# A change to a kernel

A Trainium2 kernel in Tile for eight cores. Each change is traced through the code before it is run; then its result is given, and at the end why.

## The inputs

From the reference program:

~~~python
kernel_name = 'mk_recurrent_d1_jaxref_r2_4894c2'
_drawn_inputs = setup_float32
def setup_float32(seed: int=0):
    np.random.seed(seed)
    _w = jnp.asarray
    def _L0_attn_setup():
        import jax, jax.numpy as jnp
        import numpy as np
        LN_EPS = 1e-05
        key = jax.random.key(0)
        ks = jax.random.split(key, 5)
        B, S, E, H = (4, 512, 512, 16)
        sd = E ** (-0.5)
        return {'x': jax.random.normal(ks[0], (B, S, E), jnp.float32), 'Wq': jax.random.normal(ks[1], (E, E), jnp.float32) * sd, 'Wk': jax.random.normal(ks[2], (E, E), jnp.float32) * sd, 'Wv': jax.random.normal(ks[3], (E, E), jnp.float32) * sd, 'bias_table': jax.random.normal(ks[4], (2 * S - 1, H), jnp.float32) * 0.02, 'ln_gamma': jnp.ones((E,), jnp.float32), 'ln_beta': jnp.zeros((E,), jnp.float32)}
    _L0_attn_in = _L0_attn_setup()
    def _L0_ffn_setup():
        import jax, jax.numpy as jnp
        import numpy as np
        import math
        BETA = 0.9
        THRESHOLD = 1.0
        NUM_STEPS = 5
        ALPHA = 2.0
        @jax.custom_vjp
        def spike_fn(u):
            return (u > 0).astype(u.dtype)
        def _spike_fwd(u):
            return (spike_fn(u), u)
        def _spike_bwd(u, g):
            s = jnp.pi / 2.0 * ALPHA * u
            return (g * (ALPHA / 2.0) / (1.0 + s * s),)
        spike_fn.defvjp(_spike_fwd, _spike_bwd)
        key = jax.random.key(0)
        k1, k2, k3 = jax.random.split(key, 3)
        n_embd = 512
        x = jax.random.normal(k1, (4, 1024, n_embd), dtype=jnp.float32)
        W_fc = jax.random.normal(k2, (4 * n_embd, n_embd), dtype=jnp.float32) / math.sqrt(n_embd)
        W_proj = jax.random.normal(k3, (n_embd, 4 * n_embd), dtype=jnp.float32) / math.sqrt(4 * n_embd)
        return {'x': x, 'W_fc': W_fc, 'W_proj': W_proj}
    _L0_ffn_in = _L0_ffn_setup()
    _d = {'L0_attn_x': _L0_attn_in['x'], 'L0_attn_Wq': _L0_attn_in['Wq'], 'L0_attn_Wk': _L0_attn_in['Wk'], 'L0_attn_Wv': _L0_attn_in['Wv'], 'L0_attn_bias_table': _L0_attn_in['bias_table'], 'L0_attn_ln_gamma': _L0_attn_in['ln_gamma'], 'L0_attn_ln_beta': _L0_attn_in['ln_beta'], 'L0_ffn_W_fc': _L0_ffn_in['W_fc'], 'L0_ffn_W_proj': _L0_ffn_in['W_proj']}
    _x0 = _d['L0_attn_x']
    _d['L0_attn_x'] = jax.random.normal(jax.random.fold_in(jax.random.key(0), 1), (8, 1024, 512), dtype=_x0.dtype)
    del _x0
    return _d
def setup_float32(seed=0):
    import zlib
    import numpy as np
    out = dict(_drawn_inputs(seed))
    spreads = {'L0_attn_ln_gamma': (1.0, 0.2), 'L0_attn_ln_beta': (0.0, 0.1)}
    factors = {'L0_attn_Wq': 6.036, 'L0_attn_Wk': 5.863}
    for name, (base, spread) in spreads.items():
        noise = np.random.default_rng([zlib.crc32(name.encode()), seed]).standard_normal(out[name].shape)
        drawn = base * np.exp(spread * noise) if base else spread * noise
        out[name] = jnp.asarray(drawn.astype(out[name].dtype))
    for name, factor in factors.items():
        out[name] = (out[name] * factor).astype(out[name].dtype)
    return out
def setup_inputs():
    return {k: jnp.asarray(v).astype(jnp.bfloat16) for k, v in setup_float32(0).items()}
~~~

## The kernel

This version passes the check below.

~~~python
import numpy as np
import concourse.bass as bass
import concourse.tile as tile
from concourse import mybir
from concourse.masks import make_identity
BF = mybir.dt.bfloat16
F32 = mybir.dt.float32
AF = mybir.ActivationFunctionType
ALU = mybir.AluOpType
PSUM = bass.MemoryType.PSUM
DRAM = bass.MemoryType.DRAM
S, E, H, D, F = 1024, 512, 16, 32, 2048
NB, EK, FT = 8, 4, 16
SCALE = E ** -0.5
LN_EPS = 1e-5
SHIFT = 4.0
XW = 1152
TABW = 1280
def input_shard_spec():
    return {"L0_attn_x": (("core_a", "core_b", "hbm"), None, None)}
def _spike_count(y):
    mem = np.float32(0.0)
    count = 0
    for _ in range(5):
        reset = np.float32(1.0) if mem - np.float32(1.0) > 0 else np.float32(0.0)
        mem = np.float32(np.float32(np.float32(0.9) * mem) + y) - reset
        count += int(mem - np.float32(1.0) > 0)
    return count
def _spike_thresholds():
    found = []
    for k in range(1, 6):
        lo, hi = np.float32(0.0), np.float32(2.0)
        while np.nextafter(lo, hi) < hi:
            mid = np.float32((lo + hi) / np.float32(2.0))
            if _spike_count(mid) >= k:
                hi = mid
            else:
                lo = mid
        found.append(float(lo))
    return found
def kernel(tc, ins, outs):
    nc = tc.nc
    out = outs[0]
    x_in = ins["L0_attn_x"]
    groups = [list(range(8))]
    thresholds = _spike_thresholds()
    levels = [(k / 5.0) / (1.0 + np.exp(-k / 5.0)) for k in range(1, 6)]
    import contextlib
    with contextlib.ExitStack() as stack:
        pool = lambda name, bufs, **kw: stack.enter_context(tc.tile_pool(name=name, bufs=bufs, **kw))
        const = pool("const", 1)
        raw_pool = pool("raw", 2)
        small = pool("small", 8)
        work = pool("work", 2)
        ppool = pool("p", 18)
        xtoep = pool("xtoep", 2)
        hpool = pool("h", 1)
        gat = pool("gat", 2)
        dram = pool("dram", 1, space=DRAM)
        sc_pool = pool("sc", 2, space=PSUM)
        misc_pool = pool("misc", 2, space=PSUM)
        pv_pool = pool("pv", 2, space=PSUM)
        def misc(shape, dt=F32):
            return misc_pool.tile(shape, dt, name="misc", tag="misc")
        ident = const.tile([128, 128], BF, name="ident")
        make_identity(nc, ident[:])
        negone = const.tile([128, 128], BF, name="negone")
        nc.vector.memset(negone[:], -1.0)
        blk = const.tile([128, 128], BF, name="blk")
        nc.vector.memset(blk[:], 0.0)
        for j in range(4):
            nc.vector.memset(blk[32 * j:32 * j + 32, 32 * j:32 * j + 32], 1.0)
        expo = const.tile([128, 1], F32, name="expo")
        nc.gpsimd.memset(expo[:], 0.5)
        nexpo = const.tile([128, 1], F32, name="nexpo")
        nc.gpsimd.memset(nexpo[:], -0.5)
        x_sb = const.tile([128, NB, E], BF, name="x_sb")
        for t in range(NB):
            nc.sync.dma_start(out=x_sb[:, t, :], in_=x_in[0, t * 128:(t + 1) * 128, :])
        def load_raw(w, rows, cols, r0):
            a = rows // 128
            r = raw_pool.tile([128, a, cols], BF, name="raw", tag="raw")
            nc.sync.dma_start(out=r[:], in_=w[r0:r0 + rows, :].rearrange("(a p) c -> p a c", p=128))
            return r
        xnT = const.tile([128, EK, S], BF, name="xnT")
        xnR = hpool.tile([128, EK, S], BF, name="xnR", tag="hT")
        def norm_stats(src):
            st = small.tile([128, 6], F32, name="st", tag="st")
            nc.vector.bn_stats(st[:], src)
            mv = small.tile([128, 2], F32, name="mv", tag="mv")
            nc.vector.bn_aggr(mv[:], st[:])
            rstd = small.tile([128, 1], F32, name="rstd", tag="rstd")
            nc.gpsimd.tensor_scalar(rstd[:], mv[:, 1:2], LN_EPS, None, op0=ALU.add)
            nc.gpsimd.tensor_tensor(rstd[:], rstd[:], nexpo[:], op=ALU.pow)
            return mv, rstd
        for t in range(NB):
            mv, rstd = norm_stats(x_sb[:, t, :])
            xn = work.tile([128, E], BF, name="xn", tag="xn")
            nc.vector.tensor_scalar(xn[:], x_sb[:, t, :], mv[:, 0:1], rstd[:], op0=ALU.subtract, op1=ALU.mult)
            ps = misc([128, EK, 128], BF)
            for e in range(EK):
                nc.tensor.transpose(ps[:, e, :], xn[:, e * 128:(e + 1) * 128], ident[:])
            nc.scalar.copy(xnT[:, :, t * 128:(t + 1) * 128], ps[:])
            for e in range(EK):
                nc.vector.tensor_copy(xnR[:, e, t * 128:(t + 1) * 128], ps[:, e, ::-1])
        WT = {}
        def transpose_qkv(nm, engine):
            w = ins["L0_attn_W" + nm]
            r = load_raw(w, 512, 512, 0)
            if nm == "q":
                wt = const.tile([128, EK, 512], BF, name="wqT")
            else:
                if "kv" not in WT:
                    WT["kv"] = gat.tile([128, 2, EK, 512], BF, name="wkvT", tag="every")
                wt = WT["kv"][:, 0 if nm == "k" else 1]
            WT[nm] = wt
            for a in range(4):
                ps = misc([128, EK, 128], BF)
                for e in range(EK):
                    nc.tensor.transpose(ps[:, e, :], r[:, a, e * 128:(e + 1) * 128], ident[:])
                engine(wt[:, :, a * 128:(a + 1) * 128], ps[:])
        transpose_qkv("k", nc.vector.tensor_copy)
        transpose_qkv("q", nc.vector.tensor_copy)
        transpose_qkv("v", nc.vector.tensor_copy)
        kT = const.tile([128, 4, S], BF, name="kT")
        qT = const.tile([128, 4, S], BF, name="qT")
        kvar = const.tile([128, 4], F32, name="kvar")
        SH = {}
        def proj_k(g):
            for c in range(2):
                ps = misc([128, 512])
                for e in range(EK):
                    nc.tensor.matmul(ps[:], WT["k"][:, e, g * 128:(g + 1) * 128], xnR[:, e, c * 512:(c + 1) * 512],
                                     start=e == 0, stop=e == EK - 1)
                nc.vector.tensor_copy(kT[:, g, c * 512:(c + 1) * 512], ps[:])
            ksq = work.tile([128, S], BF, name="ksq", tag="ksq", bufs=1)
            nc.vector.tensor_tensor(ksq[:], kT[:, g, :], kT[:, g, :], op=ALU.mult)
            ps = misc([128, 512])
            for c in range(2):
                nc.tensor.matmul(ps[:], blk[:], ksq[:, c * 512:(c + 1) * 512], start=c == 0, stop=c == 1)
            nc.vector.tensor_reduce(kvar[:, g:g + 1], ps[:], axis=mybir.AxisListType.X, op=ALU.add)
            nc.vector.tensor_scalar(kvar[:, g:g + 1], kvar[:, g:g + 1], SHIFT * SHIFT / (D * S), None, op0=ALU.mult)
        def proj_q(g, hf):
            cols = slice(hf * 512, hf * 512 + 512)
            ps = misc([128, 512])
            for e in range(EK):
                nc.tensor.matmul(ps[:], WT["q"][:, e, g * 128:(g + 1) * 128], xnT[:, e, cols],
                                 start=e == 0, stop=e == EK - 1)
            nc.vector.tensor_copy(qT[:, g, cols], ps[:])
            qsq = work.tile([128, 512], BF, name="qsq", tag="qsq", bufs=1)
            nc.vector.tensor_tensor(qsq[:], qT[:, g, cols], qT[:, g, cols], op=ALU.mult)
            ps2 = misc([128, 512])
            nc.tensor.matmul(ps2[:], blk[:], qsq[:], start=True, stop=True)
            msq = work.tile([128, 512], F32, name="msq", tag="msq", bufs=1)
            nc.vector.tensor_scalar(msq[:], ps2[:], kvar[:, g:g + 1], None, op0=ALU.mult)
            sh = work.tile([128, 512], BF, name="shift", tag="shift", bufs=4)
            SH[(g, hf)] = sh
            nc.gpsimd.tensor_tensor(sh[:], msq[:], expo[:].broadcast_to([128, 512]), op=ALU.pow)
        V1 = const.tile([128, NB, H, 34], BF, name="V1")
        nc.gpsimd.memset(V1[:, :, :, 32:33], 1.0)
        def proj_v(tb):
            ps = misc([128, 512])
            for e in range(EK):
                nc.tensor.matmul(ps[:], xnR[:, e, tb * 128:(tb + 1) * 128], WT["v"][:, e, :],
                                 start=e == 0, stop=e == EK - 1)
            nc.vector.tensor_copy(V1[:, tb, :, 0:32], ps[:].rearrange("p (h d) -> p h d", d=32))
        VP = []
        def prefix_v():
            Vp = gat.tile([128, NB - 1, E], BF, name="Vp", tag="every")
            VP.append(Vp)
            acc = work.tile([128, E], F32, name="vacc", tag="vacc", bufs=1)
            for i in range(7):
                v = V1[:, i, :, 0:32]
                av = acc[:].rearrange("p (h d) -> p h d", d=32)
                if i == 0:
                    nc.gpsimd.tensor_copy(av, v)
                else:
                    nc.gpsimd.tensor_tensor(av, av, v, op=ALU.add)
                nc.gpsimd.tensor_copy(Vp[:, i, :], acc[:])
        tabd = dram.tile([H, TABW], BF, name="tabd")
        def table():
            rows = 2 * 512 - 1
            tab = work.tile([128, 8, H], BF, name="tab", tag="tab", bufs=1)
            nc.scalar.dma_start(out=tab[:, 0:7, :], in_=ins["L0_attn_bias_table"][0:896, :].rearrange("(a p) h -> p a h", p=128))
            nc.scalar.dma_start(out=tab[0:127, 7, :], in_=ins["L0_attn_bias_table"][896:rows, :])
            ps = misc([128, 8, 128], BF)
            for a in range(8):
                n = 128 if a < 7 else 127
                nc.tensor.transpose(ps[0:H, a, 0:n], tab[0:n, a, :], ident[0:n, 0:n])
            tabT = work.tile([H, TABW], BF, name="tabT", tag="tabT", bufs=1)
            flat = ps[0:H].rearrange("p a c -> p (a c)")
            nc.vector.tensor_copy(tabT[:, 0:rows], flat[:, 0:rows])
            nc.vector.tensor_copy(tabT[:, rows:TABW], flat[:, rows - 1:rows].broadcast_to([H, TABW - rows]))
            nc.scalar.dma_start(out=tabd[:], in_=tabT[:])
        o_sb = const.tile([128, NB, E], BF, name="o_sb")
        started = set()
        def bias_pair(pr):
            ps = misc([128, NB, 2, 32])
            for jj in range(2):
                h = pr * 2 + jj
                xt = xtoep.tile([128, XW], BF, name="xt", tag="xt")
                src = bass.AP(tabd.tensor, tabd.offset + h * TABW, [[1, 128], [1, XW]])
                nc.sync.dma_start(out=xt[:], in_=src)
                for dd in range(0, -8, -1):
                    nb = NB + dd
                    nc.tensor.matmul(ps[:, 0:nb, jj, :], xt[:, (dd + 7) * 128:(dd + 8) * 128], V1[:, -dd:NB, h, 0:32],
                                     start=dd == 0, stop=False)
                nc.tensor.matmul(ps[:, 1:NB, jj, :], xt[:, 1024:1152], VP[0][:, :, h * 32:h * 32 + 32], start=False, stop=True)
            for hf in range(2):
                ov = o_sb[:, hf * 4:hf * 4 + 4, pr * 64:pr * 64 + 64]
                src = ps[:, hf * 4:hf * 4 + 4].rearrange("p s j d -> p s (j d)")
                if (pr, hf) in started:
                    nc.vector.tensor_tensor(ov, ov, src, op=ALU.add)
                else:
                    nc.vector.tensor_copy(ov, src)
                started.add((pr, hf))
        P = {}
        def burst(u, tb):
            hf, g = divmod(u, 4)
            pp = [ppool.tile([128, 2, 512], BF, name="p", tag="p") for _ in range(2)]
            P[(u, tb)] = pp
            sc = [sc_pool.tile([128, 2, 512], F32, name="sc", tag="sc") for _ in range(2)]
            for j in range(4):
                r = slice(32 * j, 32 * j + 32)
                nc.tensor.matmul(sc[j // 2][:, j % 2, :], kT[r, g, tb * 128:(tb + 1) * 128], qT[r, g, hf * 512:hf * 512 + 512],
                                 start=True, stop=False, tile_position=(32 * j, 0))
            for j in range(4):
                r = slice(32 * j, 32 * j + 1)
                nc.tensor.matmul(sc[j // 2][:, j % 2, :], negone[r, :], SH[(g, hf)][r, :],
                                 start=False, stop=True, tile_position=(32 * j, 0))
            for i in range(2):
                nc.scalar.activation(pp[i][:], sc[i][:], AF.Exp, scale=SCALE)
        rsum = const.tile([128, 2, H, 4], F32, name="rsum")
        def pv(u, i):
            hf, g = divmod(u, 4)
            ps = pv_pool.tile([128, 2, 4, 33], F32, name="pv", tag="pv")
            for jj in range(2):
                j = 2 * i + jj
                h = g * 4 + j
                for sb in range(4):
                    for tb in range(NB):
                        nc.tensor.matmul(ps[:, jj, sb, :], P[(u, tb)][i][:, jj, sb * 128:(sb + 1) * 128], V1[:, tb, h, 0:33],
                                         start=tb == 0, stop=tb == NB - 1)
            h0 = g * 4 + 2 * i
            rs = rsum[:, hf, h0:h0 + 2, :]
            nc.vector.tensor_copy(rs, ps[:, :, :, 32])
            rcp = small.tile([128, 2, 4], F32, name="rcp", tag="rcp")
            nc.vector.reciprocal(rcp[:], rs)
            rb = rcp[:].unsqueeze(3).broadcast_to([128, 2, 4, 32])
            ov = o_sb[:, hf * 4:hf * 4 + 4, h0 * 32:h0 * 32 + 64].rearrange("p s (j d) -> p j s d", j=2)
            if (h0 // 2, hf) in started:
                tmp = work.tile([128, 2, 4, 32], F32, name="tmp", tag="tmp")
                nc.vector.tensor_tensor(tmp[:], ps[:, :, :, 0:32], rb, op=ALU.mult)
                nc.gpsimd.tensor_tensor(ov, ov, tmp[:], op=ALU.add)
            else:
                nc.vector.tensor_tensor(ov, ps[:, :, :, 0:32], rb, op=ALU.mult)
            started.add((h0 // 2, hf))
        wfcT = const.tile([128, EK, F], BF, name="wfcT")
        wpT = const.tile([128, FT, E], BF, name="wpT")
        def transpose_fc(q):
            r = load_raw(ins["L0_ffn_W_fc"], 512, 512, q * 512)
            for a in range(4):
                ps = misc([128, EK, 128], BF)
                for e in range(EK):
                    nc.tensor.transpose(ps[:, e, :], r[:, a, e * 128:(e + 1) * 128], ident[:])
                ft = q * 4 + a
                nc.vector.tensor_copy(wfcT[:, :, ft * 128:(ft + 1) * 128], ps[:])
        def transpose_proj(a):
            r = load_raw(ins["L0_ffn_W_proj"], 128, F, a * 128)
            for f4 in range(4):
                ps = misc([128, 4, 128], BF)
                for i in range(4):
                    ft = f4 * 4 + i
                    nc.tensor.transpose(ps[:, i, :], r[:, 0, ft * 128:(ft + 1) * 128], ident[:])
                nc.vector.tensor_copy(wpT[:, f4 * 4:f4 * 4 + 4, a * 128:(a + 1) * 128], ps[:])
        hT = {}
        def fc(hf, ft):
            if ft == 0:
                hT[hf] = hpool.tile([128, FT, 512], BF, name="hT", tag="hT")
            ps = misc([128, 512])
            for e in range(EK):
                nc.tensor.matmul(ps[:], wfcT[:, e, ft * 128:(ft + 1) * 128], xnT[:, e, hf * 512:hf * 512 + 512],
                                 start=e == 0, stop=e == EK - 1)
            u = work.tile([128, 512], BF, name="u", tag="u")
            nc.vector.tensor_scalar(u[:], ps[:], 0.0, None, op0=ALU.max)
            nc.gpsimd.tensor_tensor(hT[hf][:, ft, :], u[:], u[:], op=ALU.mult)
        g_sb = const.tile([128, NB, E], BF, name="g_sb")
        def proj(hf, tt):
            ps = misc([128, 512])
            for ft in range(FT):
                nc.tensor.matmul(ps[:], hT[hf][:, ft, tt * 128:(tt + 1) * 128], wpT[:, ft, :],
                                 start=ft == 0, stop=ft == FT - 1)
            y = work.tile([128, 512], F32, name="y", tag="y")
            nc.vector.tensor_copy(y[:], ps[:])
            gt = g_sb[:, hf * 4 + tt, :]
            nc.vector.tensor_scalar(gt, y[:], thresholds[0], float(levels[0]), op0=ALU.is_gt, op1=ALU.mult)
            for k in range(1, 5):
                lv = work.tile([128, 512], BF, name="lv", tag="lv")
                nc.vector.tensor_scalar(lv[:], y[:], thresholds[k], float(levels[k]), op0=ALU.is_gt, op1=ALU.mult)
                nc.vector.tensor_tensor(gt, gt, lv[:], op=ALU.max)
        gamma = const.tile([128, E], BF, name="gamma")
        beta = const.tile([128, E], BF, name="beta")
        for t, nm in ((gamma, "gamma"), (beta, "beta")):
            p = ins["L0_attn_ln_" + nm]
            nc.scalar.dma_start(out=t[:], in_=p[:].unsqueeze(0).broadcast_to([128, E]))
        attended = set()
        projected = []
        def try_finish():
            while projected and projected[0][0] in attended:
                hf, tt = projected.pop(0)
                finish_tile(hf * 4 + tt)
        def finish_tile(sb):
            fin = gat.tile([128, E], BF, name="fin", tag="fin")
            every = gat.tile([128, 8, E], BF, name="every", tag="every")
            mv, rstd = norm_stats(o_sb[:, sb, :])
            z = work.tile([128, E], BF, name="z", tag="z")
            nc.vector.tensor_scalar(z[:], o_sb[:, sb, :], mv[:, 0:1], rstd[:], op0=ALU.subtract, op1=ALU.mult)
            nc.vector.tensor_tensor(z[:], z[:], gamma[:], op=ALU.mult)
            nc.vector.tensor_tensor(z[:], z[:], beta[:], op=ALU.add)
            nc.vector.tensor_tensor(z[:], z[:], g_sb[:, sb, :], op=ALU.mult)
            nc.vector.tensor_tensor(fin[:], z[:], x_sb[:, sb, :], op=ALU.add)
            with tc.collective(replica_groups=groups, shared_outs=[every[:]], sems=1) as cc:
                (recv,) = cc.sems
                inc = cc.remote_dma_broadcast_einops(every[:], fin[:], remote_sem=recv, repeat="R p e -> S p R e")
                cc.wait_inc(recv, inc, acquire=[every[:]])
            nc.sync.dma_start(out=out[:, sb * 128:(sb + 1) * 128, :].rearrange("r p e -> p r e"), in_=every[:])
        proj_k(0)
        proj_q(0, 0)
        table()
        filler = []
        def add(cost, fn, *a, by=99):
            filler.append((cost, fn, a, by))
        for tb in range(NB):
            add(1.05, proj_v, tb, by=1)
        for g in range(1, 4):
            add(2.5, proj_k, g, by=g)
            add(1.3, proj_q, g, 0, by=g)
        add(0.0, prefix_v)
        for pr in range(8):
            add(1.4, bias_pair, pr, by=pr // 2 + 2)
        for q in range(4):
            add(1.1, transpose_fc, q)
            for ft in range(q * 4, q * 4 + 4):
                add(1.05, fc, 0, ft)
        for a in range(4):
            add(1.1, transpose_proj, a)
        for tt in range(4):
            add(4.2, proj, 0, tt)
        for ft in range(FT):
            add(1.05, fc, 1, ft)
        for tt in range(4):
            add(4.2, proj, 1, tt)
        late = [(1.3, proj_q, (g, 1), 4 + g) for g in range(4)]
        total = sum(f[0] for f in filler) + 5.2
        credit = 0.0
        def emit(i=0):
            nonlocal credit
            c, fn, a, by = filler.pop(i)
            credit -= c
            fn(*a)
            if fn is proj:
                projected.append(a)
            try_finish()
        for u in range(8):
            while any(f[3] <= u for f in filler):
                emit(next(i for i, f in enumerate(filler) if f[3] <= u))
            if u >= 4:
                pass
            for tb in range(NB):
                burst(u, tb)
                if u > 0 and tb in (0, 1):
                    pv(u - 1, tb)
                    if u == 4 and tb == 1:
                        attended.add(0)
                if tb == 4 and u >= 3 and late:
                    filler.insert(0, late.pop(0))
                credit += total / 64.0
                while filler and credit >= filler[0][0]:
                    emit()
        pv(7, 0)
        pv(7, 1)
        while filler:
            emit()
        attended.add(1)
        try_finish()
~~~

## The check

Each version is built for the chip and then run in the instruction-level simulator with its race detector on. The run must end, and the outputs must be finite and agree with the reference within bounds. A version can fail by a data race, a semaphore race, a deadlock, NaN or inf, wrong values, a read of memory that it has not written, or a refusal by the build. The simulator fills memory that was never written with NaN and refuses most reads of bytes that still belong to an earlier tile. Tile gives a tile its slot at its first write; tiles of one tag take their slots in the order in which the code first writes them, while other ready work may be reordered; a deadlock over slots is found when the kernel is built.

## Change 1, to the kernel above

~~~diff
--- before.py
+++ after.py
@@ -1,3 +1,4 @@
+import contextlib
 import numpy as np
 import concourse.bass as bass
 import concourse.tile as tile
@@ -5,6 +6,7 @@
 from concourse.masks import make_identity
 BF = mybir.dt.bfloat16
 F32 = mybir.dt.float32
+I32 = mybir.dt.int32
 AF = mybir.ActivationFunctionType
 ALU = mybir.AluOpType
 PSUM = bass.MemoryType.PSUM
@@ -14,10 +16,19 @@
 SCALE = E ** -0.5
 LN_EPS = 1e-5
 SHIFT = 4.0
+SUM_LO, SUM_HI = 1e-30, 1e30
 XW = 1152
 TABW = 1280
+MESH = ("core_a", "core_b", "hbm")
 def input_shard_spec():
-    return {"L0_attn_x": (("core_a", "core_b", "hbm"), None, None)}
+    return {
+        "L0_attn_x": (MESH, None, None),
+        "L0_attn_Wq": (("core_a", "core_b"), "hbm"),
+        "L0_attn_Wk": (("core_a", "core_b"), "hbm"),
+        "L0_attn_Wv": (("core_a", "core_b"), "hbm"),
+        "L0_ffn_W_fc": (MESH, None),
+        "L0_ffn_W_proj": (None, MESH),
+    }
 def _spike_count(y):
     mem = np.float32(0.0)
     count = 0
@@ -45,83 +56,88 @@
     groups = [list(range(8))]
     thresholds = _spike_thresholds()
     levels = [(k / 5.0) / (1.0 + np.exp(-k / 5.0)) for k in range(1, 6)]
-    import contextlib
     with contextlib.ExitStack() as stack:
         pool = lambda name, bufs, **kw: stack.enter_context(tc.tile_pool(name=name, bufs=bufs, **kw))
         const = pool("const", 1)
-        raw_pool = pool("raw", 2)
         small = pool("small", 8)
         work = pool("work", 2)
-        ppool = pool("p", 18)
+        ppool = pool("p", 25)
         xtoep = pool("xtoep", 2)
-        hpool = pool("h", 1)
         gat = pool("gat", 2)
         dram = pool("dram", 1, space=DRAM)
-        sc_pool = pool("sc", 2, space=PSUM)
+        sc_pool = pool("sc", 3, space=PSUM)
         misc_pool = pool("misc", 2, space=PSUM)
-        pv_pool = pool("pv", 2, space=PSUM)
         def misc(shape, dt=F32):
             return misc_pool.tile(shape, dt, name="misc", tag="misc")
+        x_sb = const.tile([128, NB, E], BF, name="x_sb")
+        wsh = ppool.tile([128, 3, 256], BF, name="wsh", tag="p")
+        for i, nm in enumerate("kqv"):
+            nc.scalar.dma_start(out=wsh[:, i, :], in_=ins["L0_attn_W" + nm][:, :])
+        for t in range(NB):
+            nc.sync.dma_start(out=x_sb[:, t, :], in_=x_in[0, t * 128:(t + 1) * 128, :])
+        tab = work.tile([128, 8, H], BF, name="tab", tag="tab", bufs=1)
+        rows = 2 * 512 - 1
+        nc.scalar.dma_start(out=tab[:, 0:7, :], in_=ins["L0_attn_bias_table"][0:896, :].rearrange("(a p) h -> p a h", p=128))
+        nc.scalar.dma_start(out=tab[0:127, 7, :], in_=ins["L0_attn_bias_table"][896:rows, :])
+        fsh = ppool.tile([128, 2, 512], BF, name="fsh", tag="p")
+        nc.scalar.dma_start(out=fsh[:], in_=ins["L0_ffn_W_fc"][:, :].rearrange("(i p) c -> p i c", p=128))
+        psh = ppool.tile([128, 4, 256], BF, name="psh", tag="p")
+        nc.scalar.dma_start(out=psh[:], in_=ins["L0_ffn_W_proj"][:, :].rearrange("(a p) c -> p a c", p=128))
+        gamma = const.tile([128, E], BF, name="gamma")
+        beta = const.tile([128, E], BF, name="beta")
+        for t, nm in ((gamma, "gamma"), (beta, "beta")):
+            nc.scalar.dma_start(out=t[:], in_=ins["L0_attn_ln_" + nm][:].unsqueeze(0).broadcast_to([128, E]))
         ident = const.tile([128, 128], BF, name="ident")
         make_identity(nc, ident[:])
+        flip = const.tile([128, 128], BF, name="flip")
+        nc.vector.tensor_copy(flip[:], ident[:, ::-1])
         negone = const.tile([128, 128], BF, name="negone")
         nc.vector.memset(negone[:], -1.0)
         blk = const.tile([128, 128], BF, name="blk")
         nc.vector.memset(blk[:], 0.0)
         for j in range(4):
             nc.vector.memset(blk[32 * j:32 * j + 32, 32 * j:32 * j + 32], 1.0)
-        expo = const.tile([128, 1], F32, name="expo")
-        nc.gpsimd.memset(expo[:], 0.5)
-        nexpo = const.tile([128, 1], F32, name="nexpo")
-        nc.gpsimd.memset(nexpo[:], -0.5)
-        x_sb = const.tile([128, NB, E], BF, name="x_sb")
-        for t in range(NB):
-            nc.sync.dma_start(out=x_sb[:, t, :], in_=x_in[0, t * 128:(t + 1) * 128, :])
-        def load_raw(w, rows, cols, r0):
-            a = rows // 128
-            r = raw_pool.tile([128, a, cols], BF, name="raw", tag="raw")
-            nc.sync.dma_start(out=r[:], in_=w[r0:r0 + rows, :].rearrange("(a p) c -> p a c", p=128))
-            return r
+        onecol = const.tile([128, 1], BF, name="onecol")
+        nc.vector.memset(onecol[:], 1.0)
+        def gather(dst, src):
+            with tc.collective(replica_groups=groups, shared_outs=[dst[:]], sems=1) as cc:
+                (recv,) = cc.sems
+                inc = cc.remote_dma_broadcast_einops(dst[:], src, remote_sem=recv, repeat="R p f -> S p R f")
+                cc.wait_inc(recv, inc, acquire=[dst[:]])
+        wq_all = gat.tile([128, 8, 768], BF, name="wq_all", tag="big")
+        wmine = ppool.tile([128, 3, 2, 128], BF, name="wmine", tag="p")
+        ps = misc([128, 3, 2, 128], BF)
+        for i in range(3):
+            for j in range(2):
+                nc.tensor.transpose(ps[:, i, j, :], wsh[:, i, j * 128:(j + 1) * 128], ident[:])
+        nc.vector.tensor_copy(wmine[:], ps[:])
+        gather(wq_all, wmine[:].rearrange("p i j c -> p (i j c)"))
+        wview = wq_all[:].rearrange("p (a b) (i j c) -> p a b i j c", b=2, i=3, j=2)
+        def wqkv(nm, g, e):
+            return wview[:, g, e // 2, "kqv".index(nm), e % 2, :]
         xnT = const.tile([128, EK, S], BF, name="xnT")
-        xnR = hpool.tile([128, EK, S], BF, name="xnR", tag="hT")
+        xnR = [ppool.tile([128, 2, 512], BF, name="xnR", tag="p") for _ in range(EK)]
         def norm_stats(src):
             st = small.tile([128, 6], F32, name="st", tag="st")
             nc.vector.bn_stats(st[:], src)
             mv = small.tile([128, 2], F32, name="mv", tag="mv")
             nc.vector.bn_aggr(mv[:], st[:])
             rstd = small.tile([128, 1], F32, name="rstd", tag="rstd")
-            nc.gpsimd.tensor_scalar(rstd[:], mv[:, 1:2], LN_EPS, None, op0=ALU.add)
-            nc.gpsimd.tensor_tensor(rstd[:], rstd[:], nexpo[:], op=ALU.pow)
+            nc.vector.tensor_scalar(rstd[:], mv[:, 1:2], LN_EPS, -0.5, op0=ALU.add, op1=ALU.pow)
             return mv, rstd
         for t in range(NB):
             mv, rstd = norm_stats(x_sb[:, t, :])
             xn = work.tile([128, E], BF, name="xn", tag="xn")
             nc.vector.tensor_scalar(xn[:], x_sb[:, t, :], mv[:, 0:1], rstd[:], op0=ALU.subtract, op1=ALU.mult)
+            ps = sc_pool.tile([128, EK, 128], F32, name="xr", tag="sc")
+            for e in range(EK):
+                nc.tensor.matmul(ps[:, e, :], xn[:, e * 128:(e + 1) * 128], flip[:], start=e == 0, stop=e == EK - 1)
+            for e in range(EK):
+                nc.scalar.copy(xnR[e][:, t // 4, (t % 4) * 128:(t % 4 + 1) * 128], ps[:, e, :])
             ps = misc([128, EK, 128], BF)
             for e in range(EK):
                 nc.tensor.transpose(ps[:, e, :], xn[:, e * 128:(e + 1) * 128], ident[:])
             nc.scalar.copy(xnT[:, :, t * 128:(t + 1) * 128], ps[:])
-            for e in range(EK):
-                nc.vector.tensor_copy(xnR[:, e, t * 128:(t + 1) * 128], ps[:, e, ::-1])
-        WT = {}
-        def transpose_qkv(nm, engine):
-            w = ins["L0_attn_W" + nm]
-            r = load_raw(w, 512, 512, 0)
-            if nm == "q":
-                wt = const.tile([128, EK, 512], BF, name="wqT")
-            else:
-                if "kv" not in WT:
-                    WT["kv"] = gat.tile([128, 2, EK, 512], BF, name="wkvT", tag="every")
-                wt = WT["kv"][:, 0 if nm == "k" else 1]
-            WT[nm] = wt
-            for a in range(4):
-                ps = misc([128, EK, 128], BF)
-                for e in range(EK):
-                    nc.tensor.transpose(ps[:, e, :], r[:, a, e * 128:(e + 1) * 128], ident[:])
-                engine(wt[:, :, a * 128:(a + 1) * 128], ps[:])
-        transpose_qkv("k", nc.vector.tensor_copy)
-        transpose_qkv("q", nc.vector.tensor_copy)
-        transpose_qkv("v", nc.vector.tensor_copy)
         kT = const.tile([128, 4, S], BF, name="kT")
         qT = const.tile([128, 4, S], BF, name="qT")
         kvar = const.tile([128, 4], F32, name="kvar")
@@ -130,43 +146,40 @@
             for c in range(2):
                 ps = misc([128, 512])
                 for e in range(EK):
-                    nc.tensor.matmul(ps[:], WT["k"][:, e, g * 128:(g + 1) * 128], xnR[:, e, c * 512:(c + 1) * 512],
-                                     start=e == 0, stop=e == EK - 1)
+                    nc.tensor.matmul(ps[:], wqkv("k", g, e), xnR[e][:, c, :], start=e == 0, stop=e == EK - 1)
                 nc.vector.tensor_copy(kT[:, g, c * 512:(c + 1) * 512], ps[:])
-            ksq = work.tile([128, S], BF, name="ksq", tag="ksq", bufs=1)
-            nc.vector.tensor_tensor(ksq[:], kT[:, g, :], kT[:, g, :], op=ALU.mult)
-            ps = misc([128, 512])
-            for c in range(2):
-                nc.tensor.matmul(ps[:], blk[:], ksq[:, c * 512:(c + 1) * 512], start=c == 0, stop=c == 1)
-            nc.vector.tensor_reduce(kvar[:, g:g + 1], ps[:], axis=mybir.AxisListType.X, op=ALU.add)
-            nc.vector.tensor_scalar(kvar[:, g:g + 1], kvar[:, g:g + 1], SHIFT * SHIFT / (D * S), None, op0=ALU.mult)
+            junk = work.tile([128, S], BF, name="ksq", tag="ksq", bufs=1)
+            ss = small.tile([128, 1], F32, name="ss", tag="ss")
+            nc.scalar.activation(junk[:], kT[:, g, :], AF.Square, accum_out=ss[:])
+            ssb = small.tile([128, 1], BF, name="ssb", tag="ssb")
+            nc.vector.tensor_copy(ssb[:], ss[:])
+            ps = misc([128, 1])
+            nc.tensor.matmul(ps[:], blk[:], ssb[:], start=True, stop=True)
+            nc.vector.tensor_scalar(kvar[:, g:g + 1], ps[:], SHIFT * SHIFT / (D * S), None, op0=ALU.mult)
         def proj_q(g, hf):
             cols = slice(hf * 512, hf * 512 + 512)
             ps = misc([128, 512])
             for e in range(EK):
-                nc.tensor.matmul(ps[:], WT["q"][:, e, g * 128:(g + 1) * 128], xnT[:, e, cols],
-                                 start=e == 0, stop=e == EK - 1)
+                nc.tensor.matmul(ps[:], wqkv("q", g, e), xnT[:, e, cols], start=e == 0, stop=e == EK - 1)
             nc.vector.tensor_copy(qT[:, g, cols], ps[:])
             qsq = work.tile([128, 512], BF, name="qsq", tag="qsq", bufs=1)
             nc.vector.tensor_tensor(qsq[:], qT[:, g, cols], qT[:, g, cols], op=ALU.mult)
             ps2 = misc([128, 512])
             nc.tensor.matmul(ps2[:], blk[:], qsq[:], start=True, stop=True)
-            msq = work.tile([128, 512], F32, name="msq", tag="msq", bufs=1)
-            nc.vector.tensor_scalar(msq[:], ps2[:], kvar[:, g:g + 1], None, op0=ALU.mult)
-            sh = work.tile([128, 512], BF, name="shift", tag="shift", bufs=4)
+            sh = work.tile([128, 512], BF, name="shift", tag="shift", bufs=5)
             SH[(g, hf)] = sh
-            nc.gpsimd.tensor_tensor(sh[:], msq[:], expo[:].broadcast_to([128, 512]), op=ALU.pow)
+            nc.vector.tensor_scalar(sh[:], ps2[:], kvar[:, g:g + 1], 0.5, op0=ALU.mult, op1=ALU.pow)
         V1 = const.tile([128, NB, H, 34], BF, name="V1")
         nc.gpsimd.memset(V1[:, :, :, 32:33], 1.0)
         def proj_v(tb):
             ps = misc([128, 512])
             for e in range(EK):
-                nc.tensor.matmul(ps[:], xnR[:, e, tb * 128:(tb + 1) * 128], WT["v"][:, e, :],
-                                 start=e == 0, stop=e == EK - 1)
+                nc.tensor.matmul(ps[:].rearrange("p (a c) -> p a c", a=4), xnR[e][:, tb // 4, (tb % 4) * 128:(tb % 4 + 1) * 128],
+                                 wview[:, :, e // 2, 2, e % 2, :], start=e == 0, stop=e == EK - 1)
             nc.vector.tensor_copy(V1[:, tb, :, 0:32], ps[:].rearrange("p (h d) -> p h d", d=32))
         VP = []
         def prefix_v():
-            Vp = gat.tile([128, NB - 1, E], BF, name="Vp", tag="every")
+            Vp = gat.tile([128, NB - 1, E], BF, name="Vp", tag="big")
             VP.append(Vp)
             acc = work.tile([128, E], F32, name="vacc", tag="vacc", bufs=1)
             for i in range(7):
@@ -179,10 +192,6 @@
                 nc.gpsimd.tensor_copy(Vp[:, i, :], acc[:])
         tabd = dram.tile([H, TABW], BF, name="tabd")
         def table():
-            rows = 2 * 512 - 1
-            tab = work.tile([128, 8, H], BF, name="tab", tag="tab", bufs=1)
-            nc.scalar.dma_start(out=tab[:, 0:7, :], in_=ins["L0_attn_bias_table"][0:896, :].rearrange("(a p) h -> p a h", p=128))
-            nc.scalar.dma_start(out=tab[0:127, 7, :], in_=ins["L0_attn_bias_table"][896:rows, :])
             ps = misc([128, 8, 128], BF)
             for a in range(8):
                 n = 128 if a < 7 else 127
@@ -191,9 +200,27 @@
             flat = ps[0:H].rearrange("p a c -> p (a c)")
             nc.vector.tensor_copy(tabT[:, 0:rows], flat[:, 0:rows])
             nc.vector.tensor_copy(tabT[:, rows:TABW], flat[:, rows - 1:rows].broadcast_to([H, TABW - rows]))
-            nc.scalar.dma_start(out=tabd[:], in_=tabT[:])
+            nc.sync.dma_start(out=tabd[:], in_=tabT[:])
+        wfcT = const.tile([128, 8, EK * 256], BF, name="wfcT")
+        wpT = const.tile([128, 8, 2 * E], BF, name="wpT")
+        def share_fc():
+            mine = ppool.tile([128, EK, 2, 128], BF, name="fmine", tag="p")
+            for i in range(2):
+                ps = misc([128, EK, 128], BF)
+                for e in range(EK):
+                    nc.tensor.transpose(ps[:, e, :], fsh[:, i, e * 128:(e + 1) * 128], ident[:])
+                nc.vector.tensor_copy(mine[:, :, i, :], ps[:])
+            gather(wfcT, mine[:].rearrange("p e i c -> p (e i c)"))
+        def share_proj():
+            mine = ppool.tile([128, 2, 4, 128], BF, name="pmine", tag="p")
+            for i in range(2):
+                ps = misc([128, 4, 128], BF)
+                for a in range(4):
+                    nc.tensor.transpose(ps[:, a, :], psh[:, a, i * 128:(i + 1) * 128], ident[:])
+                nc.vector.tensor_copy(mine[:, i, :, :], ps[:])
+            gather(wpT, mine[:].rearrange("p i a c -> p (i a c)"))
+        o_bias = const.tile([128, NB, E], BF, name="o_bias")
         o_sb = const.tile([128, NB, E], BF, name="o_sb")
-        started = set()
         def bias_pair(pr):
             ps = misc([128, NB, 2, 32])
             for jj in range(2):
@@ -206,14 +233,7 @@
                     nc.tensor.matmul(ps[:, 0:nb, jj, :], xt[:, (dd + 7) * 128:(dd + 8) * 128], V1[:, -dd:NB, h, 0:32],
                                      start=dd == 0, stop=False)
                 nc.tensor.matmul(ps[:, 1:NB, jj, :], xt[:, 1024:1152], VP[0][:, :, h * 32:h * 32 + 32], start=False, stop=True)
-            for hf in range(2):
-                ov = o_sb[:, hf * 4:hf * 4 + 4, pr * 64:pr * 64 + 64]
-                src = ps[:, hf * 4:hf * 4 + 4].rearrange("p s j d -> p s (j d)")
-                if (pr, hf) in started:
-                    nc.vector.tensor_tensor(ov, ov, src, op=ALU.add)
-                else:
-                    nc.vector.tensor_copy(ov, src)
-                started.add((pr, hf))
+            nc.vector.tensor_copy(o_bias[:, :, pr * 64:pr * 64 + 64], ps[:].rearrange("p s j d -> p s (j d)"))
         P = {}
         def burst(u, tb):
             hf, g = divmod(u, 4)
@@ -233,10 +253,9 @@
         rsum = const.tile([128, 2, H, 4], F32, name="rsum")
         def pv(u, i):
             hf, g = divmod(u, 4)
-            ps = pv_pool.tile([128, 2, 4, 33], F32, name="pv", tag="pv")
+            ps = misc([128, 2, 4, 33])
             for jj in range(2):
-                j = 2 * i + jj
-                h = g * 4 + j
+                h = g * 4 + 2 * i + jj
                 for sb in range(4):
                     for tb in range(NB):
                         nc.tensor.matmul(ps[:, jj, sb, :], P[(u, tb)][i][:, jj, sb * 128:(sb + 1) * 128], V1[:, tb, h, 0:33],
@@ -247,133 +266,138 @@
             rcp = small.tile([128, 2, 4], F32, name="rcp", tag="rcp")
             nc.vector.reciprocal(rcp[:], rs)
             rb = rcp[:].unsqueeze(3).broadcast_to([128, 2, 4, 32])
-            ov = o_sb[:, hf * 4:hf * 4 + 4, h0 * 32:h0 * 32 + 64].rearrange("p s (j d) -> p j s d", j=2)
-            if (h0 // 2, hf) in started:
-                tmp = work.tile([128, 2, 4, 32], F32, name="tmp", tag="tmp")
-                nc.vector.tensor_tensor(tmp[:], ps[:, :, :, 0:32], rb, op=ALU.mult)
-                nc.gpsimd.tensor_tensor(ov, ov, tmp[:], op=ALU.add)
-            else:
-                nc.vector.tensor_tensor(ov, ps[:, :, :, 0:32], rb, op=ALU.mult)
-            started.add((h0 // 2, hf))
-        wfcT = const.tile([128, EK, F], BF, name="wfcT")
-        wpT = const.tile([128, FT, E], BF, name="wpT")
-        def transpose_fc(q):
-            r = load_raw(ins["L0_ffn_W_fc"], 512, 512, q * 512)
-            for a in range(4):
-                ps = misc([128, EK, 128], BF)
-                for e in range(EK):
-                    nc.tensor.transpose(ps[:, e, :], r[:, a, e * 128:(e + 1) * 128], ident[:])
-                ft = q * 4 + a
-                nc.vector.tensor_copy(wfcT[:, :, ft * 128:(ft + 1) * 128], ps[:])
-        def transpose_proj(a):
-            r = load_raw(ins["L0_ffn_W_proj"], 128, F, a * 128)
-            for f4 in range(4):
-                ps = misc([128, 4, 128], BF)
-                for i in range(4):
-                    ft = f4 * 4 + i
-                    nc.tensor.transpose(ps[:, i, :], r[:, 0, ft * 128:(ft + 1) * 128], ident[:])
-                nc.vector.tensor_copy(wpT[:, f4 * 4:f4 * 4 + 4, a * 128:(a + 1) * 128], ps[:])
+            sl = (slice(None), slice(hf * 4, hf * 4 + 4), slice(h0 * 32, h0 * 32 + 64))
+            ov = o_sb[sl].rearrange("p s (j d) -> p j s d", j=2)
+            bv = o_bias[sl].rearrange("p s (j d) -> p j s d", j=2)
+            tmp = work.tile([128, 2, 4, 32], F32, name="tmp", tag="tmp")
+            nc.vector.tensor_tensor(tmp[:], ps[:, :, :, 0:32], rb, op=ALU.mult)
+            nc.gpsimd.tensor_tensor(ov, bv, tmp[:], op=ALU.add)
         hT = {}
         def fc(hf, ft):
-            if ft == 0:
-                hT[hf] = hpool.tile([128, FT, 512], BF, name="hT", tag="hT")
+            if ft % 2 == 0:
+                hT[(hf, ft // 2)] = ppool.tile([128, 2, 512], BF, name="hT", tag="p")
             ps = misc([128, 512])
             for e in range(EK):
-                nc.tensor.matmul(ps[:], wfcT[:, e, ft * 128:(ft + 1) * 128], xnT[:, e, hf * 512:hf * 512 + 512],
-                                 start=e == 0, stop=e == EK - 1)
+                nc.tensor.matmul(ps[:], wfcT[:, ft // 2, e * 256 + (ft % 2) * 128:e * 256 + (ft % 2) * 128 + 128],
+                                 xnT[:, e, hf * 512:hf * 512 + 512], start=e == 0, stop=e == EK - 1)
             u = work.tile([128, 512], BF, name="u", tag="u")
             nc.vector.tensor_scalar(u[:], ps[:], 0.0, None, op0=ALU.max)
-            nc.gpsimd.tensor_tensor(hT[hf][:, ft, :], u[:], u[:], op=ALU.mult)
-        g_sb = const.tile([128, NB, E], BF, name="g_sb")
+            nc.gpsimd.tensor_tensor(hT[(hf, ft // 2)][:, ft % 2, :], u[:], u[:], op=ALU.mult)
+        G = {}
         def proj(hf, tt):
             ps = misc([128, 512])
             for ft in range(FT):
-                nc.tensor.matmul(ps[:], hT[hf][:, ft, tt * 128:(tt + 1) * 128], wpT[:, ft, :],
-                                 start=ft == 0, stop=ft == FT - 1)
+                nc.tensor.matmul(ps[:], hT[(hf, ft // 2)][:, ft % 2, tt * 128:(tt + 1) * 128],
+                                 wpT[:, ft // 2, (ft % 2) * E:(ft % 2 + 1) * E], start=ft == 0, stop=ft == FT - 1)
             y = work.tile([128, 512], F32, name="y", tag="y")
             nc.vector.tensor_copy(y[:], ps[:])
-            gt = g_sb[:, hf * 4 + tt, :]
-            nc.vector.tensor_scalar(gt, y[:], thresholds[0], float(levels[0]), op0=ALU.is_gt, op1=ALU.mult)
+            gt = work.tile([128, E], BF, name="g", tag="g", bufs=4)
+            G[hf * 4 + tt] = gt
+            nc.vector.tensor_scalar(gt[:], y[:], thresholds[0], float(levels[0]), op0=ALU.is_gt, op1=ALU.mult)
             for k in range(1, 5):
                 lv = work.tile([128, 512], BF, name="lv", tag="lv")
                 nc.vector.tensor_scalar(lv[:], y[:], thresholds[k], float(levels[k]), op0=ALU.is_gt, op1=ALU.mult)
-                nc.vector.tensor_tensor(gt, gt, lv[:], op=ALU.max)
-        gamma = const.tile([128, E], BF, name="gamma")
-        beta = const.tile([128, E], BF, name="beta")
-        for t, nm in ((gamma, "gamma"), (beta, "beta")):
-            p = ins["L0_attn_ln_" + nm]
-            nc.scalar.dma_start(out=t[:], in_=p[:].unsqueeze(0).broadcast_to([128, E]))
-        attended = set()
-        projected = []
-        def try_finish():
-            while projected and projected[0][0] in attended:
-                hf, tt = projected.pop(0)
-                finish_tile(hf * 4 + tt)
-        def finish_tile(sb):
-            fin = gat.tile([128, E], BF, name="fin", tag="fin")
-            every = gat.tile([128, 8, E], BF, name="every", tag="every")
+                nc.vector.tensor_tensor(gt[:], gt[:], lv[:], op=ALU.max)
+        def normed(sb):
             mv, rstd = norm_stats(o_sb[:, sb, :])
-            z = work.tile([128, E], BF, name="z", tag="z")
+            z = work.tile([128, E], BF, name="z", tag="z", bufs=3)
             nc.vector.tensor_scalar(z[:], o_sb[:, sb, :], mv[:, 0:1], rstd[:], op0=ALU.subtract, op1=ALU.mult)
             nc.vector.tensor_tensor(z[:], z[:], gamma[:], op=ALU.mult)
             nc.vector.tensor_tensor(z[:], z[:], beta[:], op=ALU.add)
-            nc.vector.tensor_tensor(z[:], z[:], g_sb[:, sb, :], op=ALU.mult)
+            return z
+        def finish(sb, z):
+            fin = gat.tile([128, E], BF, name="fin", tag="fin")
+            every = gat.tile([128, 8, E], BF, name="every", tag="big")
+            nc.vector.tensor_tensor(z[:], z[:], G[sb][:], op=ALU.mult)
             nc.vector.tensor_tensor(fin[:], z[:], x_sb[:, sb, :], op=ALU.add)
-            with tc.collective(replica_groups=groups, shared_outs=[every[:]], sems=1) as cc:
-                (recv,) = cc.sems
-                inc = cc.remote_dma_broadcast_einops(every[:], fin[:], remote_sem=recv, repeat="R p e -> S p R e")
-                cc.wait_inc(recv, inc, acquire=[every[:]])
+            gather(every, fin[:])
             nc.sync.dma_start(out=out[:, sb * 128:(sb + 1) * 128, :].rearrange("r p e -> p r e"), in_=every[:])
+        def check_sums():
+            ok = work.tile([128, 128], F32, name="ok", tag="ok", bufs=1)
+            rs = rsum[:].rearrange("p a h s -> p (a h s)")
+            nc.vector.tensor_scalar(ok[:], rs, SUM_LO, None, op0=ALU.is_ge)
+            nc.vector.scalar_tensor_tensor(ok[:], rs, SUM_HI, ok[:], op0=ALU.is_le, op1=ALU.mult)
+            low = small.tile([128, 1], BF, name="low", tag="low", bufs=1)
+            nc.vector.tensor_reduce(low[:], ok[:], axis=mybir.AxisListType.X, op=ALU.min)
+            ps = misc([1, 1])
+            nc.tensor.matmul(ps[:], low[:], onecol[:], start=True, stop=True)
+            flag = small.tile([1, 1], I32, name="flag", tag="flag", bufs=1)
+            nc.vector.tensor_copy(flag[:], ps[:])
+            return flag
+        def true_max_attention():
+            with tc.For_i(0, NB, 1) as sb:
+                qs = work.tile([128, 4, 128], BF, name="qs", tag="qsq", bufs=1)
+                nc.vector.tensor_copy(qs[:], qT[:, :, bass.ds(sb * 128, 128)])
+                for h in range(H):
+                    g, j = divmod(h, 4)
+                    r = slice(32 * j, 32 * j + 32)
+                    sc = sc_pool.tile([128, 2, 512], F32, name="sc", tag="sc")
+                    for c in range(2):
+                        nc.tensor.matmul(sc[:, c, :], qs[r, g, :], kT[r, g, c * 512:(c + 1) * 512],
+                                         start=True, stop=True, tile_position=(32 * j, 0))
+                    mx = small.tile([128, 1], F32, name="mx", tag="mx")
+                    nc.vector.tensor_reduce(mx[:], sc[:].rearrange("p a c -> p (a c)"), axis=mybir.AxisListType.X, op=ALU.max)
+                    nc.vector.tensor_scalar(mx[:], mx[:], -SCALE, None, op0=ALU.mult)
+                    p = ppool.tile([128, 2, 512], BF, name="ps_", tag="p")
+                    nc.scalar.activation(p[:], sc[:], AF.Exp, scale=SCALE, bias=mx[:])
+                    pT = ppool.tile([128, 2, 512], BF, name="pT", tag="p")
+                    for c in range(2):
+                        ps = misc([128, 4, 128], BF)
+                        for i in range(4):
+                            nc.tensor.transpose(ps[:, i, :], p[:, c, i * 128:(i + 1) * 128], ident[:])
+                        nc.vector.tensor_copy(pT[:, c, :], ps[:].rearrange("p i c -> p (i c)"))
+                    ps = misc([128, 33])
+                    for tb in range(NB):
+                        nc.tensor.matmul(ps[:], pT[:, tb // 4, (tb % 4) * 128:(tb % 4 + 1) * 128], V1[:, tb, h, 0:33],
+                                         start=tb == 0, stop=tb == NB - 1)
+                    rc = small.tile([128, 1], F32, name="rc", tag="rc")
+                    nc.vector.reciprocal(rc[:], ps[:, 32:33])
+                    sl = (slice(None), bass.ds(sb, 1), slice(h * 32, h * 32 + 32))
+                    nc.vector.scalar_tensor_tensor(o_sb[sl].rearrange("p s d -> p (s d)"), ps[:, 0:32], rc[:],
+                                                   o_bias[sl].rearrange("p s d -> p (s d)"), op0=ALU.mult, op1=ALU.add)
         proj_k(0)
         proj_q(0, 0)
         table()
+        share_fc()
+        share_proj()
         filler = []
         def add(cost, fn, *a, by=99):
             filler.append((cost, fn, a, by))
         for tb in range(NB):
             add(1.05, proj_v, tb, by=1)
-        for g in range(1, 4):
+        add(2.5, proj_k, 1, by=1)
+        add(1.3, proj_q, 1, 0, by=1)
+        add(0.0, prefix_v, by=1)
+        add(1.8, bias_pair, 0, by=1)
+        add(1.8, bias_pair, 1, by=1)
+        for g in range(2, 4):
             add(2.5, proj_k, g, by=g)
             add(1.3, proj_q, g, 0, by=g)
-        add(0.0, prefix_v)
-        for pr in range(8):
-            add(1.4, bias_pair, pr, by=pr // 2 + 2)
-        for q in range(4):
-            add(1.1, transpose_fc, q)
-            for ft in range(q * 4, q * 4 + 4):
+            add(1.8, bias_pair, 2 * g - 2, by=g)
+            add(1.8, bias_pair, 2 * g - 1, by=g)
+        add(1.3, proj_q, 0, 1, by=4)
+        add(1.8, bias_pair, 6, by=4)
+        add(1.8, bias_pair, 7, by=4)
+        for g in range(1, 4):
+            add(1.3, proj_q, g, 1, by=4 + g)
+            for ft in range(g * 4 - 4, g * 4):
                 add(1.05, fc, 0, ft)
-        for a in range(4):
-            add(1.1, transpose_proj, a)
-        for tt in range(4):
-            add(4.2, proj, 0, tt)
-        for ft in range(FT):
-            add(1.05, fc, 1, ft)
-        for tt in range(4):
-            add(4.2, proj, 1, tt)
-        late = [(1.3, proj_q, (g, 1), 4 + g) for g in range(4)]
-        total = sum(f[0] for f in filler) + 5.2
+        for ft in range(12, 16):
+            add(1.05, fc, 0, ft)
+        total = sum(f[0] for f in filler)
         credit = 0.0
         def emit(i=0):
             nonlocal credit
             c, fn, a, by = filler.pop(i)
             credit -= c
             fn(*a)
-            if fn is proj:
-                projected.append(a)
-            try_finish()
         for u in range(8):
             while any(f[3] <= u for f in filler):
                 emit(next(i for i, f in enumerate(filler) if f[3] <= u))
-            if u >= 4:
-                pass
             for tb in range(NB):
                 burst(u, tb)
                 if u > 0 and tb in (0, 1):
                     pv(u - 1, tb)
-                    if u == 4 and tb == 1:
-                        attended.add(0)
-                if tb == 4 and u >= 3 and late:
-                    filler.insert(0, late.pop(0))
                 credit += total / 64.0
                 while filler and credit >= filler[0][0]:
                     emit()
@@ -381,5 +405,17 @@
         pv(7, 1)
         while filler:
             emit()
-        attended.add(1)
-        try_finish()
+        flag = check_sums()
+        proj(0, 0)
+        good = nc.values_load(flag[0:1, 0:1], min_val=0, max_val=128)
+        with tc.If(good < 128):
+            true_max_attention()
+        z = normed(0)
+        for sb in range(NB):
+            if sb:
+                z = normed(sb)
+                if sb == 4:
+                    for ft in range(FT):
+                        fc(1, ft)
+                proj(sb // 4, sb % 4)
+            finish(sb, z)
~~~

### Trace

1. Hunks in diff order.
 - Specs: Wq/Wk/Wv split 4 × 2, W_fc by rows, W_proj by columns.
 - Pools: `raw`, `h` and `pv` go; `p` goes 18 to 25, `sc` goes 2 to 3; gat tag `every` becomes `big`.
 - Loads move to the top; `wsh`, `fsh`, `psh` use tag `p`; new `flip`, `onecol`.
 - `gather` fills `wq_all`, and later `wfcT` and `wpT`.
 - `xnR` becomes four `p` tiles written from a `flip` matmul in a `sc` slot.
 - `norm_stats` and `proj_q` take `pow` on VectorE; `proj_k` uses Square with `accum_out`.
 - `o_bias` is new; `pv` uses `misc`; `hT` uses `p`; `G` replaces `g_sb`.
 - `check_sums`, `values_load`, `tc.If` and `true_max_attention` are new; the filler list and the tail are rewritten.

2. Do the shards land where the matmuls read? Each core has a [128,256] piece of Wk. With rank 4a+2b+h, as x and `out` order ranks, the row block is rank//2 and the column half is rank%2. `wmine[p,i,j,c]` holds W[row c, column j*128+p]. `wview` is `(a b) (i j c)`, and `wview[:, g, e // 2, i, e % 2, :]` gives W[g*128+c, e*128+p], matching the old `wt`. For e=3 this is half 1, j=1, column 384: right. In `proj_v` the moving view [128,4,128] runs over a, output features 0 to 511: right.

3. FFN shards. `fsh` holds 256 rows; `mine` is (e i c), read at `wfcT[:, ft // 2, e * 256 + (ft % 2) * 128`. For ft=15: rank 7, i=1, rows 1920 to 2047. W_proj's shard is [512,256]; `mine` is (i a c), read at `(ft % 2) * E`, with a*128+c the output feature. Both agree.

4. Is `xnR` still the block reversal? xn.T @ `flip`, with `flip = ident[:, ::-1]`, puts column c at 127-c, exact in fp32. Four matmuls share one bank with `start=e == 0` only. The Trainium skill's PSUM page says the first clears the bank's bits and later ones overwrite where the bit is clear, so disjoint columns are correct. `xnR[e]` columns t//4, t%4 match the readers in `proj_k` and `proj_v`.

5. PSUM: `sc` is [128,2,512] fp32, two banks, times 3 = 6; `misc` has 2. Total 8, exact. `misc` tiles are at most 2048 bytes: [128,8,128] bf16 is 2048, and pv's 264 fp32 is 1056. The pv groups each finish before the next start clears the bits, and they use separate columns.

6. SBUF sum, bytes per partition.
 - const: x_sb, xnT, kT, qT, o_bias, o_sb 49152; wfcT and wpT 32768; V1 8704; four 256-byte matrices 1024; rsum 512; gamma/beta 2048; kvar/onecol 64 = 94272.
 - p 51200; xtoep 4608; big 2×12288 plus fin 2048 = 26624.
 - work: xn 2048, tab 256, ksq 2048, qsq 1024, shift 5120, vacc 2048, tabT 2560, tmp 2048, u 2048, y 4096, g 4096, lv 2048, z 3072, ok 512 = 33024.
 - small: eight tags × 8 × 32 = 2048, plus 64 = 2112.
 - 35 placeholder removed The former version sums the same way to 212064, so the new one is slightly smaller. It fits.

7. Can tag `p` deadlock with 25 slots? Order of first writes: wsh, fsh, psh, wmine, xnR×4, fmine, pmine, then P and hT. At u=1 P reaches 18, and with xnR (4) and the two shares that is 24. xnR dies with `proj_k(3)`, forced before burst(3,0). Late: P(6) holds 16 and hT up to 8, giving 24; burst(7,0) wants 2, so its second tile may wait for `pv(6,0)`. Does that pv need the waiting exp? The scores go to `sc`, which has 3 slots, so PE issues the burst's matmuls and goes on to pv.

8. A second path: pv also needs `misc`, whose holder may be an fc waiting for a `u` buffer, whose GpSimd reader waits for a `p` slot. Each hT allocation in the loop comes either before burst(u,0), with at most 16+8=24 live, or after `pv(u-1, 0)` in the order. No hT write precedes in code the pv that must release its slot, so the chain does not close. In the tail P is freed, and 8+8 hT tiles fit.

9. Other slots. `shift` has 5: the sixth write, (1,1), needs (0,0), read last in u=0, and (3,1) needs (2,0). `big`: wq_all lives to `proj_q(3,1)`, Vp to `bias_pair(7)`; the first `every` comes later. `g` has 4 and each `G[sb]` is consumed in trip `sb`. `z` has 3.

10. Order of `o_bias` against pv: `prefix_v` and pairs 0, 1 have by=1, before `pv(0,*)` in u=1; pairs 2, 3 by=2; pairs 6, 7 by=4, before `pv(3,*)`. `next(...)` takes list order, so all `proj_v` precede `prefix_v`. qT half 1 for u=4 is forced by `by=4`. Leftover fc(0) items go in `while filler`. All reads are of written bytes.

11. New operands. `pow` as op1 on VectorE, with an fp32 pointer scalar and one PSUM input, respects the one-PSUM-input limit. Whether VectorE has `pow` the Trainium skill does not say. ACT Square reads SBUF with an fp32 accumulator; `ssb` in bf16 loses up to a relative 2^-8, which only moves a shift common to numerator and row sum. GpSimd's `ov, bv, tmp` are all SBUF. `scalar_tensor_tensor` in the fallback has one PSUM input. `tensor_reduce` into bf16 `low` is a min of 0/1, exact.

12. The flag. `rsum` has 2·16·4 = 128 columns, all written by the 16 pv calls. `low` times `onecol` gives 128 when all partitions are good. Score spread: projections near 6 and 5.9, sqrt(32), times SCALE, about 9; the shift is about 4 spreads, so row sums near e^-7 to e^-15, inside 1e-30..1e30. The branch should be skipped. If taken, it rebuilds the same attention with the true maximum plus `o_bias`, over consistently reversed kT and V1.

13. Gathers. `wait_inc(recv, inc, acquire=[dst[:]])` has the form of the old collective, and sources are complete tiles. All cores issue three early gathers and eight late ones in the same code order, none inside the `If`. The early gathers' sources depend only on local loads and `ident`. No cross-core cycle appears. How semaphores are shared between neighbouring collectives is not in the printed lines.

14. Tail: `normed(0)` follows the `If`, which writes `o_sb`, and Tile tracks that dependency. `hT(0)` is read by proj(0,0..3) before fc(1) is emitted at sb=4; keys differ by hf. The removed `started` logic is replaced by one add from `o_bias`.

15. No fault is found. The riskiest new access is the `p` ring shared by P and hT; it closes because `pv(u - 1, tb)` is emitted before the fillers of that trip. Remaining doubt lies in the build accepting the `If`/`For_i` fallback, VectorE `pow` and the tight SBUF sum. The forecast is a pass.

Verdict before the run: it passes the check (chance of passing: 70 in 100).

### Result

The version deadlocked.

~~~text
concourse.bass_interp.DeadlockException: Deadlock detected!
Tile ps__3100 (needed by I-3079, BassTileConditionalBlock from kernel.py::411) is waiting for a slot of tag 'p' of pool 'p' (bufs=25); only 8 of that tag's slots are held (by hT_2157, hT_2202, hT_2429, hT_2474, hT_2559, hT_2760, hT_2805, hT_2850), but this control-flow block can't start until as many are free as its body uses.
If the tiles on a line above must be live at the same time, raise bufs= for their tag or give some of them another tag.
Core 0, ins I-3623, InstBNStats from kernel.py::122 deadlocked waiting for instruction I-3126, InstTensorScalarPtr from kernel.py::356 to complete in instruction I-3623
Core 0, ins I-3623, InstBNStats from kernel.py::122 deadlocked waiting for instruction I-3390, InstTensorScalarPtr from kernel.py::356 to complete in instruction I-3623
Core 0, ins I-3623, InstBNStats from kernels/tile_ow
~~~

## Trying a fix

The message's first line says that the conditional block waits for slots of tag 'p': 8 of 25 are held, all by `hT` tiles, and the block starts only when as many are free as its body uses. The held tiles are the eight of `hT[(0, ...)]`. `proj(0, 0)` precedes `tc.If`, but their last reader, `proj(0, 3)`, follows it, so 17 slots are free. `true_max_attention` writes 16 heads times two tiles, 32, in tag 'p'; its reservation is likely all 25. The later `proj` calls take `misc` slots after the body's, so they cannot free `hT` first. The BNStats line's waits are a consequence; the message is cut there. A repair must take `ps_` and `pT` off this ring. Tag `xt` has two slots, larger than needed and idle after `bias_pair(7)`. The body's other shared tags, `sc`, `misc` and `qsq`, hold nothing whose last use follows the block.

~~~diff
--- before.py
+++ after.py
@@ -339,7 +339,7 @@
                     nc.vector.tensor_reduce(mx[:], sc[:].rearrange("p a c -> p (a c)"), axis=mybir.AxisListType.X, op=ALU.max)
                     nc.vector.tensor_scalar(mx[:], mx[:], -SCALE, None, op0=ALU.mult)
-                    p = ppool.tile([128, 2, 512], BF, name="ps_", tag="p")
+                    p = xtoep.tile([128, 2, 512], BF, name="ps_", tag="xt")
                     nc.scalar.activation(p[:], sc[:], AF.Exp, scale=SCALE, bias=mx[:])
-                    pT = ppool.tile([128, 2, 512], BF, name="pT", tag="p")
+                    pT = xtoep.tile([128, 2, 512], BF, name="pT", tag="xt")
                     for c in range(2):
                         ps = misc([128, 4, 128], BF)
~~~

The block then needs no 'p' slot, and both `xt` slots are free before it. Each head holds one `ps_` and one `pT`: the next `ps_` waits only for transposes, the next `pT` for the earlier head's matmuls, so two slots suffice. A tile takes 2048 bytes in a 2304-byte slot, so the SBUF total does not grow. What remains is a fault hidden so far: in the gathers, the branch or the numbers. A pass is more likely than not. Chance of passing: 77 in 100.

The patched version stopped with an error in the simulator.

~~~text
concourse.bass_interp.WorkerFailure: Worker process crashed during simulation: 1 (exit code 1), 2 (exit code 1), 3 (exit code 1), 4 (exit code 1), 5 (exit code 1), 6 (exit code 1), 7 (exit code 1), 8 (exit code 1)
Worker 1 raised NotImplementedError: DVE TensorScalarPtr wait:S[DVE_88]>=10 out=[dt.float32@rstd_185_set:[[1, 128], [1, 1]]] in=[dt.float32@mv_183_set+1:[[2, 128], [1, 1]], 0.00001, -0.5] op0=AluOpType.add reverse0=False op1=AluOpType.pow reverse1=False apply_transpose=False is_tensor_scalar_addr=False is_scalar_tensor_tensor=False is_tensor_tensor_scan=False negate_second_output=False  update:S[DVE_88]++1 layer=timed_kernel: pow has no VectorE implementation on trn2 (neuron-cc rejects it); use GpSimd
(The other workers' errors are in this exception's `raised`, and on stderr.)
~~~

### A second try, on top of the first

The first fault is gone: the slot report no longer appears, and the workers ran until another fault that it had hidden. The new message names a VectorE TensorScalarPtr from mv to rstd with 0.00001 and -0.5, which is `norm_stats`; it says that VectorE has no pow on trn2 and that GpSimd is to be used. Change 1 replaced the GpSimd pair there. `proj_q` carries the same slip: `op0=ALU.mult, op1=ALU.pow` into `sh`. No other printed line uses pow. The repair restores the GpSimd `tensor_tensor` pow at both places, with `expo` and `nexpo`. GpSimd cannot read PSUM, so `msq` must return too. By the trace's sum of 211840 bytes, a tag of its own (2048) plus 64 for the constants gives 213952, above about 212,800. Tag `ksq` has one slot of 2048 bytes, enough for 512 fp32.

~~~diff
--- before.py
+++ after.py
@@ -100,4 +100,8 @@
         onecol = const.tile([128, 1], BF, name="onecol")
         nc.vector.memset(onecol[:], 1.0)
+        expo = const.tile([128, 1], F32, name="expo")
+        nc.gpsimd.memset(expo[:], 0.5)
+        nexpo = const.tile([128, 1], F32, name="nexpo")
+        nc.gpsimd.memset(nexpo[:], -0.5)
         def gather(dst, src):
             with tc.collective(replica_groups=groups, shared_outs=[dst[:]], sems=1) as cc:
@@ -124,5 +128,6 @@
             nc.vector.bn_aggr(mv[:], st[:])
             rstd = small.tile([128, 1], F32, name="rstd", tag="rstd")
-            nc.vector.tensor_scalar(rstd[:], mv[:, 1:2], LN_EPS, -0.5, op0=ALU.add, op1=ALU.pow)
+            nc.gpsimd.tensor_scalar(rstd[:], mv[:, 1:2], LN_EPS, None, op0=ALU.add)
+            nc.gpsimd.tensor_tensor(rstd[:], rstd[:], nexpo[:], op=ALU.pow)
             return mv, rstd
         for t in range(NB):
@@ -169,5 +174,7 @@
             sh = work.tile([128, 512], BF, name="shift", tag="shift", bufs=5)
             SH[(g, hf)] = sh
-            nc.vector.tensor_scalar(sh[:], ps2[:], kvar[:, g:g + 1], 0.5, op0=ALU.mult, op1=ALU.pow)
+            msq = work.tile([128, 512], F32, name="msq", tag="ksq", bufs=1)
+            nc.vector.tensor_scalar(msq[:], ps2[:], kvar[:, g:g + 1], None, op0=ALU.mult)
+            nc.gpsimd.tensor_tensor(sh[:], msq[:], expo[:].broadcast_to([128, 512]), op=ALU.pow)
         V1 = const.tile([128, NB, H, 34], BF, name="V1")
         nc.gpsimd.memset(V1[:, :, :, 32:33], 1.0)
~~~

Both pow operations take the forms that the passing kernel ran, so this error should not return. `msq` and `junk` share one slot, but each is released within its own `proj_q` or `proj_k`, so no cycle forms. The constants bring SBUF to 211904 of about 212,800 bytes. The open risk is what the early stop still hides: the new gathers, Square with its accumulator, the flag and the branch. The traced layouts hold, so a pass remains likelier. Chance of passing: 77 in 100.

The patched version passed the check.

The run confirms that the deadlock over slots is gone and that no VectorE pow is left in what it executed; it was not a run on a chip, and whether the fallback branch was taken is not shown. The patch cures both faults. It gives up pow on VectorE, some overlap between neighbouring heads of the fallback, and overlap between `junk` and `msq`. The first try said that a repair must take `ps_` and `pT` off the ring; that is too strong. Emitting `proj(0, 1)` to `proj(0, 3)` before the `If` should free the eight `hT` slots too, though it was not run.

## Why change 1 failed

Two rules decide the case. A control-flow block starts only when the slots that the tiles first written in its body use are free, as the deadlock message says, and an earlier tile whose last reader cannot run before the block, as here where the later `proj` calls take `misc` slots after the body's, keeps its slot, so that slot cannot be one of them. Here eight `hT` tiles left 17 of 25 free, and the body takes 32 tiles from the tag. The message shows that 17 were too few; that the block wanted all 25 is inferred. The kernel before the change had no control-flow block.

The second fault is one of operations: VectorE has no pow on trn2, as the second message says. The earlier kernel took its powers on GpSimd, from operands in SBUF.

On a chip. The build stops while the instructions are being ordered, so no program exists and nothing reaches a chip.

The trace in hindsight. Steps 7 and 8 went wrong by omission. Step 7 asked "Can tag `p` deadlock with 25 slots?" but its list of first writes stops at "then P and hT", leaving out both `tag="p"` tiles in `true_max_attention`. Step 8 then closed the tail with "P is freed, and 8+8 hT tiles fit", without placing the `If` between `proj(0, 0)` and `proj(0, 1)`.

Step 12 said the branch "should be skipped". That concerns the value of the flag; the block's slots must be free whichever way the flag falls. Step 14 saw that `normed(0)` follows the `If`, and that `hT(0)` is read by `proj(0,0..3)`, but never joined the two facts. Step 15 called the `p` ring closed with only P and hT in it, and its doubt about the fallback did not name the slots.

Tile schedules everything inside an `If` as a discrete unit, which pointed to counting the body as a whole.

Step 11 left VectorE `pow` open, and step 15 kept it as a doubt; the run of the first try settled it against the change. The printed diff held a warning: both replaced lines had taken `pow` on GpSimd. The SBUF total of 211840 in step 6 recounts correctly, and the patched version adds 64 bytes to it.

To carry over. When a change puts tiles inside an `If` or `For_i`, count every tile the unrolled body takes from each tag, up to `bufs`, even for a branch not expected to run, and compare with `bufs` less the slots held by tiles that are still read after the block. When it moves an operation to another engine, check that this engine has the operation.
